# A change to a kernel

A Trainium2 kernel in raw Bass. Each change is traced through the code before it is run; then its result is given, and at the end why.

## The inputs

From the reference program:

~~~python
kernel_name = 'mk_xattn_ffn_d1_seqx_r8_38d9ca'
~~~

The reference program's inputs, by name, type and shape:

~~~text
x: float32 [8, 256, 256]
ctx_2048: float32 [8, 1601, 256]
L0_xattn_W_fc: float32 [256, 256]
L0_xattn_b_fc: float32 [256]
L0_xattn_W_q: float32 [256, 256]
L0_xattn_b_q: float32 [256]
L0_xattn_W_k: float32 [256, 256]
L0_xattn_b_k: float32 [256]
L0_xattn_W_v: float32 [256, 256, 1, 1]
L0_xattn_b_v: float32 [256]
L0_ffn_gate_w: float32 [256, 8]
L0_ffn_base_gate_up: float32 [256, 1024]
L0_ffn_base_down: float32 [512, 256]
L0_ffn_expert_gate_up: float32 [8, 256, 1024]
L0_ffn_expert_down: float32 [8, 512, 256]
~~~

## The kernel

This version passes the check below. Parts that the changes do not touch are left out, as marked.

~~~python
from contextlib import ExitStack
import concourse.bass as bass
# ... lines 3 to 8 stand in the diff
P = 128
B = 8
NQ = 256
NK = 1601
D = 256
KC = D // P
H = 16
DH = D // H
PAIRS = H // 2
EPS = 1e-5
QT = NQ // P
KT = -(-NK // P)
VS = DH + 1
VW = H * VS + 32 - VS
CHUNKS = [(0, NQ)] + [(o, 256) for o in range(0, NK - 65, 256)] + [(NK - 66, 66)]
NCH = len(CHUNKS)
RANGES = [(0, 402), (402, 400), (802, 400), (NK - 400, 400)]
# ... lines 26 to 33 stand in the diff
        chunk += [("fc", c), ("proj", c - 1), ("val", c - 1)]
    chunk += [("proj", NCH - 1), ("val", NCH - 1)]
    score = [("score", n) for n in range(len(RANGES) * HQ)]
    need = [next(c for c in range(1, NCH) if min(CHUNKS[c][0] + CHUNKS[c][1], NK) >= o + w) for o, w in RANGES]
    steps = [[] for _ in range(STEPS + 1)]
    done, nc_, ns_ = {}, 0, 0
    for s in range(STEPS - 3):
        if s % KT == 2 and s > KT:
            steps[s].append(("out", s // KT - 1))
        while nc_ < len(chunk) and nc_ <= s * CHUNK_RATE:
            steps[s].append(chunk[nc_])
            done[chunk[nc_]] = s
            nc_ += 1
        quota = min(-(-(len(score) - ns_) // (STEPS - 3 - s)), MOST) if s >= 10 else 0
        for _ in range(quota):
            c = need[min(ns_, len(score) - 1) // HQ]
# ... lines 50 to 58 left out
UNITS = [u for step in SIDE for u in step]
NU = len(UNITS)
UNIT_AT = {u: n for n, u in enumerate(UNITS)}
BANKS = 3
# ... lines 63 to 67 left out
def units_before(n, phase, bank=None):
# ... lines 69 to 71 left out
def units_until(b, n, phase, bank=None):
# ... lines 73 to 82 left out
def setup(nc, t, x, weights, w_q, b_v):
    with ExitStack() as tmp:
        wraw = tmp.enter_context(nc.sbuf_tensor("wraw", [P, 3, KC, D], F32))
        xall = tmp.enter_context(nc.sbuf_tensor("xall", [P, B * QT, D], F32))
        stats = tmp.enter_context(nc.sbuf_tensor("stats", [P, B * QT, 6], F32))
        mv = tmp.enter_context(nc.sbuf_tensor("mv", [P, B * QT, 2], F32))
        half = tmp.enter_context(nc.sbuf_tensor("half", [P, B * QT], F32))
        vare = tmp.enter_context(nc.sbuf_tensor("vare", [P, B * QT], F32))
        w_in = [tmp.enter_context(nc.semaphore(f"w_in{i}")) for i in range(3)]
        x_all_in = tmp.enter_context(nc.semaphore("x_all_in"))
        small_in = tmp.enter_context(nc.semaphore("small_in"))
        w_hi_done = tmp.enter_context(nc.semaphore("w_hi_done"))
        w_lo_done = tmp.enter_context(nc.semaphore("w_lo_done"))
        stats_done = tmp.enter_context(nc.semaphore("stats_done"))
        var_done = tmp.enter_context(nc.semaphore("var_done"))
        rstd_done = tmp.enter_context(nc.semaphore("rstd_done"))
        set_done = tmp.enter_context(nc.semaphore("set_done"))
        ones_done = tmp.enter_context(nc.semaphore("ones_done"))
        with nc.Block() as block:
            @block.sync
            def _(sp):
                sp.dma_start(xall[:, :, :], x.rearrange("b (t p) d -> p (b t) d", p=P)).then_inc(x_all_in, 16)
                for i, w in enumerate(weights):
                    sp.dma_start(wraw[:, i, :, :], w.rearrange("(c p) n -> p c n", p=P)).then_inc(w_in[i], 16)
# ... lines 107 to 109 left out
                sp.dma_start(t.bv[:, :], b_v.partition_broadcast(P)).then_inc(small_in, 16)
                sp.dma_start(t.wq[:, :, :], w_q.rearrange("(c p) n -> p c n", p=P)).then_inc(small_in, 16)
                sp.wait_ge(small_in, 16 * (len(t.bias_in) + 2))
            @block.gpsimd
            def _(pool):
                pool.memset(t.ident[:, :], 0.0).then_inc(set_done, 1)
                pool.memset(half[:, :], -0.5).then_inc(set_done, 1)
                pool.wait_ge(set_done, 1)
                pool.affine_select(out=t.ident[:, :], in_=t.ident[:, :], compare_op=ALU.not_equal, fill=1.0,
                                   base=0, pattern=[[-1, P]], channel_multiplier=1).then_inc(set_done, 1)
# ... lines 120 to 128 left out
                pool.tensor_tensor(t.rstd[:, :], vare[:, :], half[:, :], ALU.pow).then_inc(rstd_done, 1)
# ... lines 130 to 132 left out
            def _(dve):
                dve.wait_ge(x_all_in, 16)
                for i in range(B * QT):
                    dve.bn_stats(stats[:, i, :], xall[:, i, :]).then_inc(stats_done, 1)
                dve.wait_ge(stats_done, B * QT)
                for i in range(B * QT):
                    dve.bn_aggr(mv[:, i, :], stats[:, i, :]).then_inc(stats_done, 1)
                dve.wait_ge(stats_done, 2 * B * QT)
                dve.tensor_scalar(vare[:, :], mv[:, :, 1], EPS, None, ALU.add).then_inc(var_done, 1)
                dve.tensor_copy(t.mean[:, :], mv[:, :, 0]).then_inc(var_done, 1)
                for i in range(3):
                    dve.wait_ge(w_hi_done, i + 1)
                    dve.tensor_tensor(t.wlo[:, i, :, :], wraw[:, i, :, :], t.whi[:, i, :, :].bitcast(F32),
                                      ALU.subtract).then_inc(w_lo_done, 1)
# ... lines 147 to 149 left out
            def _(act):
                for i in range(3):
                    act.wait_ge(w_in[i], 16)
                    act.activation(t.whi[:, i, :, :], wraw[:, i, :, :], ACT.Copy).then_inc(w_hi_done, 1)
def attention(nc, t, x, ctx_t, x1):
    with ExitStack() as ctx:
        def sb(name, shape, dt):
            return ctx.enter_context(nc.sbuf_tensor(name, shape, dt))
        def sem(name):
            return ctx.enter_context(nc.semaphore(name))
# ... lines 160 to 167 left out
        xn = fc
# ... lines 169 to 176 left out
        st = [ctx.enter_context(nc.psum_tensor(f"st{i}", [P, 4 * NQ], F32)) for i in range(2)]
        acc = ctx.enter_context(nc.psum_tensor("acc", [P, 512], F32))
        side = [ctx.enter_context(nc.psum_tensor(f"side{i}", [P, 512], F32)) for i in range(BANKS)]
# ... lines 180 to 195 left out
        exp_done = sem("exp_done")
# ... lines 197 to 201 left out
        def after(eng, s, value, first):
            if not first:
                eng.wait_ge(s, value)
# ... lines 205 to 208 left out
        def pe_unit(pe, b, par, n, phase):
            kind, c = UNITS[n]
            bank = side[n % BANKS]
            after(pe, side_free[n % BANKS], units_until(b, n, phase, n % BANKS), phase == "alone" and
                  units_before(n, phase, n % BANKS) == 0)
            if kind == "turn":
                pe.wait_ge(xn_done, QT * b + QT)
                for q in range(QT):
                    mm = pe.transpose(bank[:, q * P:(q + 1) * P], xn[:, q, c * P:(c + 1) * P], t.ident[:, :])
            elif kind == "resid":
                unit_out(pe, b, UNIT_AT["fc", 0], phase)
                for q in range(QT):
                    for k in range(KC):
                        mm = pe.transpose(bank[:, q * D + k * P:q * D + (k + 1) * P],
                                          fc[:, k, q * P:(q + 1) * P], t.ident[:, :])
            elif kind == "proj" and c == 0:
                for m in range(KC):
                    for k in range(KC):
                        mm = pe.matmul(bank[:, m * 256:m * 256 + NQ], t.wq[:, k, m * P:(m + 1) * P], fc[:, k, :],
                                       start=(k == 0), stop=(k == KC - 1))
            elif kind in ("fc", "proj"):
# ... lines 230 to 236 left out
                for m in range(KC):
                    i = 0
                    for k in range(KC):
                        for wt, mov in ((t.whi, hi), (t.whi, lo), (t.wlo, hi)):
                            mm = pe.matmul(bank[:, m * 256:m * 256 + w], wt[:, wi, k, m * P:(m + 1) * P],
# ... lines 242 to 338 left out
        def dve_dup(dve, b, par, c):
# ... lines 340 to 342 left out
            else:
                o, w = CHUNKS[c]
                lead = chunk_lead(c)
                src, dst = t.kst[par][0:32, :, o + lead:o + w], t.kst[par][64:96, :, o + lead:o + w]
            dve.tensor_copy(dst, src.bitcast(F32)).then_inc(dup_done, 1)
        def dve_unit(dve, b, par, n, phase):
            kind, c = UNITS[n]
            bank, free = side[n % BANKS], side_free[n % BANKS]
# ... lines 351 to 379 left out
        def dve_normalise_input(dve, b, par):
            dve.wait_ge(x_in, 16 * (b + 1))
            for q in range(QT):
                mean, rstd = t.mean[:, bass.ds(QT * b + q, 1)], t.rstd[:, bass.ds(QT * b + q, 1)]
# ... lines 384 to 405 left out
        def sp_load_x(sp, b, par, first):
            after(sp, x1_out, 16 * (b - 1), first)
            sp.dma_start(res[par][:, :, :], x[b].rearrange("(t p) d -> p t d", p=P)).then_inc(x_in, 16)
# ... lines 409 to 414 left out
        def sp_stack(sp, b, par, c, phase):
            sp.wait_ge(phi_done, NCH * b + c + 1)
            for part, g in ((phi, 0), (plo, 2 if c == 0 else 1)):
                if part is plo:
                    unit_out(sp, b, UNIT_AT["proj", c], phase)
                for p in range(4):
                    if c == 0:
                        for j in range(2):
                            dst = t.qst[par][32 * g + 16 * j:32 * g + 16 * j + 16, p::4, j * NQ:(j + 1) * NQ]
                            src = part[32 * p + 16 * j:32 * p + 16 * j + 16, :, 0:NQ]
                            sp.dma_start(dst.bitcast(F32), src.bitcast(F32)).then_inc(stack_in, 16)
                    else:
                        o, w = CHUNKS[c]
                        lead = chunk_lead(c)
                        dst = t.kst[par][32 * g:32 * g + 32, p::4, o + lead:o + w]
                        src = part[32 * p:32 * p + 32, :, lead:w]
                        sp.dma_start(dst.bitcast(F32), src.bitcast(F32)).then_inc(stack_in, 16)
        def pe_scores(pe, b, par, s, first):
            g, kt = divmod(s, KT)
            rows = key_tile(kt)[2]
# ... lines 435 to 437 left out
            for i in range(2):
                mm = pe.matmul(st[s % 2][0:rows, i * 2 * NQ:(i + 1) * 2 * NQ],
                               t.kst[par][0:97, 2 * g + i, kt * P:kt * P + rows],
                               t.qst[par][0:97, 2 * g + i, :], start=True, stop=True)
            mm.then_inc(st_full, 1)
        def pe_values(pe, b, par, s, first):
            g, kt = divmod(s, KT)
            rows = key_tile(kt)[2]
            pe.wait_ge(exp_done, STEPS * b + s + 1)
            if kt == 0:
                after(pe, acc_out, GROUPS * b + g, first and g == 0)
            for j in range(4):
                h = 4 * g + j
                mm = pe.matmul(acc[32 * j:32 * j + 32, 0:NQ], t.v[par][0:rows, kt, VS * h:VS * h + 32],
                               prob[s % 2][0:rows, j * NQ:(j + 1) * NQ], start=(kt == 0), stop=(kt == KT - 1))
            mm.then_inc(pv_done, 1)
        def dve_acc_out(dve, b, g, first):
            dve.wait_ge(pv_done, STEPS * b + KT * (g + 1))
            after(dve, x1_ready, GROUPS * b + g, first and g == 0)
            dve.tensor_copy(accsb[:, :], acc[:, 0:NQ]).then_inc(acc_out, 1)
        def dve_normalise(dve, b, par, n, phase):
# ... lines 459 to 463 left out
            dve.tensor_tensor(att, o[:, :, :, 0:DH], rec[:, :, :].unsqueeze(3).broadcast_to([P, QT, 4, DH]),
                              ALU.mult).then_inc(side_free[n % BANKS], 1)
# ... lines 466 to 469 left out
        def sp_store(sp, b, par):
            sp.wait_ge(x1_ready, GROUPS * (b + 1))
            sp.dma_start(x1[b].rearrange("(t p) d -> p t d", p=P), res[par][:, :, :]).then_inc(x1_out, 16)
# ... lines 473 to 483 left out
        with nc.Block() as block:
            @block.sync
            def _(sp):
                def body(b, par, first, last):
                    if not last:
                        sp_load_x(sp, b + 1, 1 - par, first)
                        sp_side(sp, b + 1, 1 - par, "beside")
                    sp_store(sp, b, par)
# ... lines 492 to 494 left out
                sp.wait_ge(x1_out, 16 * B)
# ... lines 496 to 503 left out
            def _(act):
                def body(b, par, first, last):
                    for s in range(STEPS):
                        rows = key_tile(s % KT)[2]
                        act.wait_ge(st_full, STEPS * b + s + 1)
                        after(act, pv_done, STEPS * b + s - 1, first and s < 2)
                        act.activation(prob[s % 2][0:rows, :], st[s % 2][0:rows, :], ACT.Exp,
                                       scale=float(DH) ** -0.5).then_inc(exp_done, 1)
                        for n in units_of(s, last):
                            act_unit(act, b + 1, 1 - par, n, phase_of(last))
# ... lines 514 to 517 left out
            def _(dve):
                def body(b, par, first, last):
                    if not last:
                        dve_normalise_input(dve, b + 1, 1 - par)
                    for s in range(STEPS + 1):
                        g, kt = divmod(s, KT)
                        if s == STEPS:
                            dve_acc_out(dve, b, GROUPS - 1, first)
                        elif kt == 1 and g > 0:
                            dve_acc_out(dve, b, g - 1, first)
                        for n in units_of(s, last):
                            dve_unit(dve, b + 1, 1 - par, n, phase_of(last))
# ... lines 530 to 532 left out
                batches(dve, body)
            @block.tensor
            def _(pe):
                def body(b, par, first, last):
                    for s in range(STEPS + 1):
                        if s < STEPS:
                            pe_scores(pe, b, par, s, first)
                        units = units_of(s, last)
                        before = len(units) // 2
                        for n in units[:before]:
                            pe_unit(pe, b + 1, 1 - par, n, phase_of(last))
                        if s > 0:
                            pe_values(pe, b, par, s - 1, first)
                        for n in units[before:]:
                            pe_unit(pe, b + 1, 1 - par, n, phase_of(last))
                for n in ALONE:
                    pe_unit(pe, 0, 0, n, "alone")
# ... lines 550 to 595 stand in the diff
        xnt_done = sem("xnt_done")
        logit_full = sem("logit_full")
        lt_done = sem("lt_done")
# ... lines 599 to 648 stand in the diff
                def link(op):
                    links[0] += 1
                    op.then_inc(chain, 1)
                    dve.wait_ge(chain, links[0])
                dve.wait_ge(y_in, 16)
                for i in range(T):
                    dve.bn_stats(stats[:, i, :], y[:, i, :]).then_inc(st_done, 1)
                dve.wait_ge(st_done, T)
                for i in range(T):
                    dve.bn_aggr(mv[:, i, :], stats[:, i, :]).then_inc(st_done, 1)
                dve.wait_ge(st_done, 2 * T)
# ... lines 660 to 679 stand in the diff
                                          pr[:, :, 0:e], ALU.is_gt)
                    op = dve.tensor_tensor(beats[:, :, e, e:E], pr[:, :, e:e + 1].broadcast_to([P, T, E - e]),
                                           pr[:, :, e:E], ALU.is_ge)
# ... lines 683 to 731 stand in the diff
                    pe.wait_ge(n_done, i + 1)
# ... lines 733 to 739 stand in the diff
                pe.wait_ge(xnt_done, T)
                for c in range(TC):
                    if c >= 2:
                        pe.wait_ge(lt_done, c - 1)
                    for k in range(KC):
                        mm = pe.matmul(pu[c % 2][0:E, :], gw[:, k, :], xnt[:, k, c * TW:(c + 1) * TW],
                                       start=(k == 0), stop=(k == KC - 1))
                    mm.then_inc(logit_full, 1)
                pe.wait_ge(lt_done, TC)
# ... lines 749 to 775 stand in the diff
    with ExitStack() as ctx:
        def sb(name, shape, dt):
            return ctx.enter_context(nc.sbuf_tensor(name, shape, dt))
        t = Kept()
        t.kst = [sb(f"kst{i}", [P, PAIRS, NK], F32R) for i in range(2)]
        t.qst = [sb(f"qst{i}", [P, PAIRS, 2 * NQ], F32R) for i in range(2)]
        t.v = [sb(f"v{i}", [P, KT, VW], F32) for i in range(2)]
        t.whi = sb("whi", [P, 3, KC, D], F32R)
        t.wlo = sb("wlo", [P, 3, KC, D], F32R)
        t.wq = sb("wq", [P, KC, D], F32)
        t.bias = sb("bias", [P, 3, KC], F32)
        t.bias_in = [b_fc, b_q, b_k]
        t.bv = sb("bv", [P, D], F32)
        t.ident = ident
        t.mean = sb("mean", [P, B * QT], F32)
        t.rstd = sb("rstd", [P, B * QT], F32)
        setup(nc, t, x, [w_fc, w_k, w_v], w_q, b_v)
        attention(nc, t, x, ctx_t, x1)
def program(nc, x, ctx_t, w_fc, b_fc, w_q, b_q, w_k, b_k, w_v, b_v, gate_w, gate_up, down, out):
    x1 = nc.dram_tensor("x1", [B, NQ, D], F32).ap()
    with nc.sbuf_tensor("ident", [P, P], F32) as ident:
        attend(nc, x, ctx_t, w_fc, b_fc, w_q, b_q, w_k, b_k, w_v, b_v, x1, ident)
        ffn(nc, ident, x1, gate_w, gate_up, down, out)
def kernel(**inputs):
# ... lines 800 to 803 left out
    arrays = {
        "x": a["x"],
        "ctx_t": np.ascontiguousarray(a["ctx_2048"].transpose(0, 2, 1)),
        "w_fc": np.ascontiguousarray(a["L0_xattn_W_fc"].T), "b_fc": a["L0_xattn_b_fc"],
# ... lines 808 to 821 left out
~~~

## The check

Each version is built for the chip and then run in the instruction-level simulator with its race detector on. The run must end, and the outputs must be finite and agree with the reference within bounds. A version can fail by a data race, a semaphore race, a deadlock, NaN or inf, wrong values, a read of memory that it has not written, or a refusal by the build. The simulator fills memory that was never written with NaN and refuses most reads of bytes that still belong to an earlier tile. The race detector takes semaphore waits and drains, with what follows from them, as order. Queue order serves between TensorE's matmuls and transposes, except in the row-tile case below; on another engine it does not order a compute instruction's write after an earlier compute instruction's read, whatever the distance. It also counts as data races, when nothing orders them, two engines on one PSUM bank and 32-partition quadrant, reads included; two matmuls from different row tiles of one tiling mode into one bank and quadrant; and two Pool instructions in which different Q7 cores both read or both write the same 16 partitions, the cores being counted from each operand's start partition. A wait on an engine's compute instruction covers its earlier compute instructions. Most reads of SBUF or PSUM bytes last written under another tensor's name are refused, padding included.

## Change 1, to the kernel above

~~~diff
--- before.py
+++ after.py
@@ -3,6 +3,8 @@
 from concourse import mybir
 F32 = mybir.dt.float32
 F32R = mybir.dt.float32r
+I32 = mybir.dt.int32
+U32 = mybir.dt.uint32
 ALU = mybir.AluOpType
 ACT = mybir.ActivationFunctionType
 AX = mybir.AxisListType
@@ -26,8 +28,8 @@
 HQ = H * QT
 GROUPS = 4
 STEPS = GROUPS * KT
-CHUNK_RATE = 0.7
-MOST = 6
+CHUNK_RATE = 0.75
+MOST = 5
 def side_order():
     chunk = [("turn", 0), ("turn", 1), ("fc", 0), ("resid", 0), ("proj", 0), ("fc", 1)]
     for c in range(2, NCH):
@@ -550,46 +552,88 @@
                 batches(pe, body)
 I = 512
 E = 8
+TOP = 2
 FT = I // P
-T = B * NQ // P
+N = B * NQ
+T = N // P
 TW = 512
-TC = B * NQ // TW
+TC = N // TW
+SLOT_TILES = -(-(TOP * N // P + E - 1) // 4) * 4
+RING = 4
+ROUNDS = SLOT_TILES // RING
+ROW = D + 2
+WE = KC * 2 * I + FT * D
+WD = KC * 2 * I
 def ffn(nc, ident, x1, gate_w, gate_up, down, out):
+    slot_x = nc.dram_tensor("slot_x", [SLOT_TILES * P, ROW], F32).ap()
+    part = nc.dram_tensor("part", [TOP * N + SLOT_TILES * P, D], F32).ap()
     with ExitStack() as ctx:
-        def sb(name, shape, dt):
+        def sb(name, shape, dt=F32):
             return ctx.enter_context(nc.sbuf_tensor(name, shape, dt))
         def sem(name):
             return ctx.enter_context(nc.semaphore(name))
-        y = sb("y", [P, T, D], F32)
-        stats = sb("stats2", [P, T, 6], F32)
-        mv = sb("mv2", [P, T, 2], F32)
-        vare = sb("vare2", [P, T], F32)
-        half = sb("half2", [P, T], F32)
-        rstd = sb("rstd2", [P, T], F32)
-        xn = sb("xn2", [P, 2, D], F32)
-        xnt = sb("xnt", [P, KC, T * P], F32)
-        gw = sb("gw", [P, KC, E], F32)
-        lt = sb("lt", [E, T * P], F32)
-        top = sb("top", [P, T], F32)
-        ex = sb("ex", [P, T, E], F32)
-        pr = sb("pr", [P, T, E], F32)
-        beats = sb("beats", [P, T, E, E], F32)
-        rank = sb("rank", [P, T, E], F32)
-        comb = sb("comb", [P, T, E + 1], F32)
-        wgu = [sb(f"wgu{i}", [P, KC, 2 * I], F32) for i in range(2)]
-        wdn = [sb(f"wdn{i}", [P, FT, D], F32) for i in range(2)]
-        sil = [sb(f"sil{i}", [P, TW], F32) for i in range(2)]
-        h = [sb(f"h{i}", [P, FT, TW], F32) for i in range(2)]
-        pg = [ctx.enter_context(nc.psum_tensor(f"pg{i}", [P, TW], F32)) for i in range(2)]
-        pu = [ctx.enter_context(nc.psum_tensor(f"pu{i}", [P, TW], F32)) for i in range(2)]
-        py = [ctx.enter_context(nc.psum_tensor(f"py{i}", [P, D], F32)) for i in range(4)]
+        def bank(name):
+            return ctx.enter_context(nc.psum_tensor(name, [P, 512], F32))
+        y = sb("y", [P, T, D])
+        rows = sb("rows", [P, T, ROW])
+        xnt = sb("xnt", [P, KC, N])
+        wall = sb("wall", [P, E * WE])
+        wb = sb("wb", [P, WE])
+        h = sb("h", [P, FT, TW])
+        sil = [sb(f"sil{i}", [P, TW]) for i in range(2)]
+        zeros = sb("zeros", [P, D])
+        unused = sb("unused", [P, SLOT_TILES, 2])
+        gw = sb("gw", [P, KC, E])
+        lt = h[0:E, :, :].rearrange("p a b -> p (a b)")
+        stats = sb("stats2", [P, T, 6])
+        mv = sb("mv2", [P, T, 2])
+        vare = sb("vare2", [P, T])
+        held = sb("held", [1, 1])
+        half = sb("half2", [P, T])
+        rstd = sb("rstd2", [P, T])
+        top = sb("top", [P, T])
+        ex = sb("ex", [P, T, E])
+        pr = sb("pr", [P, T, E])
+        beats = sb("beats", [P, T, E, E])
+        rank = sb("rank", [P, T, E])
+        sel = sb("sel", [P, T, E])
+        comb = sb("comb", [P, T, E])
+        below = sb("below", [P, P])
+        ones = sb("ones", [P, P])
+        scan = [sb(f"scan{i}", [P, T, E]) for i in range(2)]
+        count = sb("count", [P, E])
+        iota16 = sb("iota16", [P, T])
+        tiles = [sb(f"tiles{i}", [P, E]) for i in range(2)]
+        iota40 = sb("iota40", [1, SLOT_TILES])
+        ends = sb("ends", [1, SLOT_TILES, E])
+        expert_f = sb("expert_f", [1, SLOT_TILES])
+        expert = sb("expert", [1, SLOT_TILES], I32)
+        slot = sb("slot", [P, T, E])
+        pick = sb("pick", [P, T, E])
+        slot_f = sb("slot_f", [P, T, TOP])
+        slots = sb("slots", [P, T, TOP], U32)
+        weight = sb("weight", [P, T, TOP])
+        goal = sb("goal", [P, T, TOP], U32)
+        xg = [sb(f"xg{i}", [P, ROW]) for i in range(RING)]
+        xgt = [sb(f"xgt{i}", [P, KC, P]) for i in range(2)]
+        sg = sb("sg", [P, I])
+        hg = sb("hg", [P, I])
+        hgt = sb("hgt", [P, FT, P])
+        yg = [sb(f"yg{i}", [P, D]) for i in range(RING)]
+        first_part = wall[:, 0:T * D].rearrange("p (t d) -> p t d", d=D)
+        second_part = wall[:, T * D:2 * T * D].rearrange("p (t d) -> p t d", d=D)
+        pg = [bank(f"pg{i}") for i in range(2)]
+        pu = [bank(f"pu{i}") for i in range(2)]
+        py = [bank(f"py{i}") for i in range(4)]
         y_in = sem("y_in")
         gw_in = sem("gw_in")
-        w_in = [sem("ew_in0"), sem("ew_in1")]
+        wb_in = sem("wb_in")
+        wall_in = sem("wall_in")
+        empty_out = sem("empty_out")
+        consts = sem("consts")
         out_done = sem("out_done")
         st_done = sem("st_done")
         v_done = sem("v_done")
-        half_done = sem("half_done")
         r_done = sem("r_done")
         n_done = sem("n_done")
         turned = sem("turned")
@@ -599,50 +643,109 @@
         lt_turned = sem("lt_turned")
         chain = sem("chain")
         sub_done = sem("sub_done")
-        exp_done = sem("gate_exp_done")
-        comb_done = sem("comb_done")
+        gate_exp = sem("gate_exp")
+        sel_done = sem("sel_done")
+        count_full = sem("count_full")
+        expert_done = sem("expert_done")
+        rows_ready = sem("rows_ready")
+        rows_out = sem("rows_out")
         g_full = sem("g_full")
         sil_done = sem("sil_done")
         h_done = sem("h_done")
         y_full = sem("y_full")
         y_done = sem("y_done")
+        xg_in = [sem(f"xg_in{i}") for i in range(RING)]
+        xg_turned = sem("xg_turned")
+        xgt_done = sem("xgt_done")
+        gate_full = sem("gate_full")
+        up_full = sem("up_full")
+        sg_done = sem("sg_done")
+        hg_done = sem("hg_done")
+        hg_turned = sem("hg_turned")
+        hgt_done = sem("hgt_done")
+        yg_full = sem("yg_full")
+        yg_done = sem("yg_done")
+        yg_out = [sem(f"yg_out{i}") for i in range(RING)]
+        part_in = sem("part_in")
+        sum_done = sem("sum_done")
         def after(eng, s, value, first):
             if not first:
                 eng.wait_ge(s, value)
-        def experts(eng, body):
-            body(0, 0, True)
-            body(1, 1, False)
-            with eng.Fori(1, E // 2) as i:
-                body(2 * i, 0, False)
-                body(2 * i + 1, 1, False)
-            body(E, 0, False)
+        def before(i, r):
+            return (i, r - 1) if r else (i - 1, RING - 1)
+        def behind(i, r):
+            return (i, r + 1) if r + 1 < RING else (i + 1, 0)
+        def slot_tiles(eng, body):
+            for r in range(RING):
+                body(0, r, True)
+            with eng.Fori(1, ROUNDS) as i:
+                for r in range(RING):
+                    body(i, r, False)
         with nc.Block() as block:
             @block.sync
             def _(sp):
                 sp.dma_start(y[:, :, :], x1.rearrange("b (t p) d -> p (b t) d", p=P)).then_inc(y_in, 16)
                 sp.dma_start(gw[:, :, :], gate_w.rearrange("(k p) e -> p k e", p=P)).then_inc(gw_in, 16)
-                def load(e, par, first):
-                    after(sp, y_full, T * (e - 1), first)
-                    sp.dma_start(wgu[par][:, :, :], gate_up[e].rearrange("(k p) n -> p k n", p=P))\
-                      .then_inc(w_in[par], 16)
-                    sp.dma_start(wdn[par][:, :, :], down[e].rearrange("(k p) n -> p k n", p=P))\
-                      .then_inc(w_in[par], 16)
-                load(0, 0, True)
-                load(1, 1, True)
-                with sp.Fori(1, E // 2) as i:
-                    load(2 * i, 0, False)
-                    load(2 * i + 1, 1, False)
-                load(E, 0, False)
-                sp.wait_ge(y_done, (E + 1) * T)
-                sp.dma_start(out.rearrange("b (t p) d -> p (b t) d", p=P), y[:, :, :]).then_inc(out_done, 16)
-                sp.wait_ge(out_done, 16)
+                sp.wait_ge(consts, 6)
+                sp.dma_start(slot_x.rearrange("(t p) r -> p t r", p=P)[:, :, 0:D],
+                             zeros[:, :].unsqueeze(1).broadcast_to([P, SLOT_TILES, D])).then_inc(empty_out, 16)
+                sp.dma_start(slot_x.rearrange("(t p) r -> p t r", p=P)[:, :, D:ROW], unused[:, :, :])\
+                  .then_inc(empty_out, 16)
+                def load(w, e, s):
+                    sp.dma_start(w[:, 0:WD].rearrange("p (k n) -> p k n", k=KC),
+                                 gate_up[e].rearrange("(k p) n -> p k n", p=P)).then_inc(s, 16)
+                    sp.dma_start(w[:, WD:WE].rearrange("p (k n) -> p k n", k=FT),
+                                 down[e].rearrange("(k p) n -> p k n", p=P)).then_inc(s, 16)
+                load(wb, E, wb_in)
+                for e in range(E):
+                    load(wall[:, e * WE:(e + 1) * WE], e, wall_in)
+                sp.wait_ge(rows_out, 16 * TOP * T)
+                def body(i, r, first):
+                    after(sp, yg_out[r], 16 * i, first)
+                    sp.dma_start(xg[r][:, :], slot_x[bass.ds((RING * i + r) * P, P), :]).then_inc(xg_in[r], 16)
+                slot_tiles(sp, body)
+                for r in range(RING):
+                    sp.wait_ge(yg_out[r], 16 * ROUNDS)
+                for a, o in ((first_part, 0), (second_part, N)):
+                    sp.dma_start(a, part[o:o + N, :].rearrange("(t p) d -> p t d", p=P)).then_inc(part_in, 16)
+                for k in range(4):
+                    sp.wait_ge(sum_done, k + 1)
+                    sp.dma_start(out.rearrange("b (t p) d -> p (b t) d", p=P)[:, 4 * k:4 * k + 4, :],
+                                 y[:, 4 * k:4 * k + 4, :]).then_inc(out_done, 16)
+                sp.wait_ge(out_done, 64)
             @block.gpsimd
             def _(pool):
-                pool.memset(half[:, :], -0.5).then_inc(half_done, 1)
-                pool.memset(comb[:, :, E:E + 1], 1.0).then_inc(half_done, 1)
-                pool.wait_ge(half_done, 1)
+                pool.memset(held[:, :], 0.0)
+                pool.memset(half[:, :], -0.5).then_inc(consts, 1)
+                pool.memset(ones[:, :], 1.0).then_inc(consts, 1)
+                pool.memset(zeros[:, :], 0.0).then_inc(consts, 1)
+                pool.memset(unused[:, :, :], 0.0).then_inc(consts, 1)
+                pool.wait_ge(consts, 4)
+                pool.affine_select(out=below[:, :], in_=ones[:, :], compare_op=ALU.is_gt, fill=0.0,
+                                   base=0, pattern=[[1, P]], channel_multiplier=-1).then_inc(consts, 1)
+                pool.iota(unused[:, :, 1:2].bitcast(U32), [[P, SLOT_TILES], [1, 1]], base=TOP * N,
+                          channel_multiplier=1).then_inc(consts, 1)
+                pool.iota(iota16[:, :], [[P, T]], base=0, channel_multiplier=0,
+                          allow_small_or_imprecise_dtypes=True).then_inc(consts, 1)
+                pool.iota(iota40[:, :], [[1, SLOT_TILES]], base=0, channel_multiplier=0,
+                          allow_small_or_imprecise_dtypes=True).then_inc(consts, 1)
+                pool.iota(goal[:, :, :], [[P, T], [N, TOP]], base=0, channel_multiplier=1).then_inc(consts, 1)
                 pool.wait_ge(v_done, 1)
                 pool.tensor_tensor(rstd[:, :], vare[:, :], half[:, :], ALU.pow).then_inc(r_done, 1)
+                pool.wait_ge(empty_out, 32)
+                for k in range(TOP):
+                    pool.wait_ge(rows_ready, k + 1)
+                    for t in range(T):
+                        pool.indirect_dma_start(
+                            out=slot_x, out_offset=bass.IndirectOffsetOnAxis(ap=slots[:, t, k:k + 1], axis=0),
+                            in_=rows[:, t, :], in_offset=None).then_inc(rows_out, 16)
+                def body(i, r, first):
+                    pool.wait_ge(yg_done, RING * i + r + 1)
+                    pool.tensor_tensor(held[:, :], held[:, :], held[:, :], ALU.add)
+                    pool.indirect_dma_start(
+                        out=part, out_offset=bass.IndirectOffsetOnAxis(ap=xg[r][:, D + 1:D + 2].bitcast(U32), axis=0),
+                        in_=yg[r][:, :], in_offset=None).then_inc(yg_out[r], 16)
+                slot_tiles(pool, body)
             @block.vector
             def _(dve):
                 links = [0]
@@ -660,20 +763,18 @@
                 dve.tensor_scalar(vare[:, :], mv[:, :, 1], EPS, None, ALU.add).then_inc(v_done, 1)
                 dve.wait_ge(r_done, 1)
                 for i in range(T):
-                    if i >= 2:
-                        dve.wait_ge(turned, i - 1)
-                    dve.tensor_scalar(xn[:, i % 2, :], y[:, i, :], mv[:, i, 0:1], rstd[:, i:i + 1],
+                    dve.tensor_scalar(rows[:, i, 0:D], y[:, i, :], mv[:, i, 0:1], rstd[:, i:i + 1],
                                       ALU.subtract, ALU.mult).then_inc(n_done, 1)
                 dve.wait_ge(lt_turned, 1)
                 logits = pg[0][:, 0:T * E].rearrange("p (t e) -> p t e", e=E)
+                def by_token(a):
+                    return a[:, :].unsqueeze(2).broadcast_to([P, T, E])
                 link(dve.tensor_reduce(top[:, :], logits, AX.X, ALU.max))
-                dve.tensor_tensor(ex[:, :, :], logits, top[:, :].unsqueeze(2).broadcast_to([P, T, E]),
-                                  ALU.subtract).then_inc(sub_done, 1)
-                dve.wait_ge(exp_done, 1)
+                dve.tensor_tensor(ex[:, :, :], logits, by_token(top), ALU.subtract).then_inc(sub_done, 1)
+                dve.wait_ge(gate_exp, 1)
                 link(dve.tensor_reduce(top[:, :], ex[:, :, :], AX.X, ALU.add))
                 link(dve.reciprocal(top[:, :], top[:, :]))
-                link(dve.tensor_tensor(pr[:, :, :], ex[:, :, :], top[:, :].unsqueeze(2).broadcast_to([P, T, E]),
-                                       ALU.mult))
+                link(dve.tensor_tensor(pr[:, :, :], ex[:, :, :], by_token(top), ALU.mult))
                 for e in range(E):
                     if e > 0:
                         dve.tensor_tensor(beats[:, :, e, 0:e], pr[:, :, e:e + 1].broadcast_to([P, T, e]),
@@ -683,49 +784,134 @@
                 link(op)
                 link(dve.tensor_reduce(rank[:, :, :], beats[:, :, :, :].rearrange("p t a b -> p t b a"), AX.X,
                                        ALU.add))
-                link(dve.scalar_tensor_tensor(comb[:, :, 0:E], in0=rank[:, :, :], scalar=2.5, in1=pr[:, :, :],
-                                              op0=ALU.is_lt, op1=ALU.mult))
-                link(dve.tensor_reduce(top[:, :], comb[:, :, 0:E], AX.X, ALU.add))
+                dve.tensor_scalar(sel[:, :, :], rank[:, :, :], TOP + 0.5, None, ALU.is_lt).then_inc(sel_done, 1)
+                dve.wait_ge(sel_done, 1)
+                link(dve.tensor_tensor(comb[:, :, :], sel[:, :, :], pr[:, :, :], ALU.mult))
+                link(dve.tensor_reduce(top[:, :], comb[:, :, :], AX.X, ALU.add))
                 link(dve.reciprocal(top[:, :], top[:, :]))
-                link(dve.tensor_tensor(comb[:, :, 0:E], comb[:, :, 0:E],
-                                       top[:, :].unsqueeze(2).broadcast_to([P, T, E]), ALU.mult))
-                dve.wait_ge(half_done, 2)
-                def body(e, par, first):
-                    for c in range(TC):
-                        n = TC * e + c
-                        for f in range(FT):
-                            dve.wait_ge(sil_done, FT * n + f + 1)
-                            if f == 0:
-                                after(dve, y_full, 4 * (n - 1), first and c < 2)
-                            dve.tensor_tensor(h[c % 2][:, f, :], sil[f % 2][:, :], pu[f % 2][:, :],
-                                              ALU.mult).then_inc(h_done, 1)
-                        for q in range(4):
-                            t = 4 * c + q
-                            dve.wait_ge(y_full, 4 * n + q + 1)
-                            w = comb[:, t, :][:, bass.ds(e, 1)]
-                            dve.scalar_tensor_tensor(y[:, t, :], in0=py[q][:, :], scalar=w, in1=y[:, t, :],
-                                                     op0=ALU.mult, op1=ALU.add).then_inc(y_done, 1)
-                experts(dve, body)
+                link(dve.tensor_tensor(comb[:, :, :], comb[:, :, :], by_token(top), ALU.mult))
+                dve.wait_ge(count_full, 1)
+                total = pg[1][:, T * E:2 * T * E].rearrange("p (t e) -> p t e", e=E)
+                within = pg[1][:, 0:T * E].rearrange("p (t e) -> p t e", e=E)
+                link(dve.tensor_copy(scan[0][:, :, :], total))
+                a, step = 0, 1
+                while step < T:
+                    dve.tensor_copy(scan[1 - a][:, 0:step, :], scan[a][:, 0:step, :])
+                    link(dve.tensor_tensor(scan[1 - a][:, step:T, :], scan[a][:, step:T, :],
+                                           scan[a][:, 0:T - step, :], ALU.add))
+                    a, step = 1 - a, 2 * step
+                upto = scan[a]
+                link(dve.tensor_copy(count[:, :], upto[:, T - 1, :]))
+                link(dve.tensor_tensor(pick[:, :, :], count[:, :].unsqueeze(1).broadcast_to([P, T, E]),
+                                       iota16[:, :].unsqueeze(2).broadcast_to([P, T, E]), ALU.is_gt))
+                link(dve.tensor_reduce(tiles[0][:, :], pick[:, :, :].rearrange("p t e -> p e t"), AX.X, ALU.add))
+                b, step = 0, 1
+                while step < E:
+                    dve.tensor_copy(tiles[1 - b][:, 0:step], tiles[b][:, 0:step])
+                    link(dve.tensor_tensor(tiles[1 - b][:, step:E], tiles[b][:, step:E], tiles[b][:, 0:E - step],
+                                           ALU.add))
+                    b, step = 1 - b, 2 * step
+                ended = tiles[b]
+                link(dve.tensor_tensor(ends[:, :, :], iota40[:, :].unsqueeze(2).broadcast_to([1, SLOT_TILES, E]),
+                                       ended[0:1, :].unsqueeze(1).broadcast_to([1, SLOT_TILES, E]), ALU.is_ge))
+                link(dve.tensor_reduce(expert_f[:, :], ends[:, :, :], AX.X, ALU.add))
+                dve.tensor_scalar(expert[:, :], expert_f[:, :], float(E - 1), None, ALU.min).then_inc(expert_done, 1)
+                link(dve.tensor_tensor(slot[:, :, :], within, upto[:, :, :], ALU.add))
+                link(dve.tensor_tensor(slot[:, :, :], slot[:, :, :], total, ALU.subtract))
+                link(dve.scalar_tensor_tensor(slot[:, :, 1:E], in0=ended[:, 0:E - 1].unsqueeze(1)
+                                              .broadcast_to([P, T, E - 1]), scalar=float(P),
+                                              in1=slot[:, :, 1:E], op0=ALU.mult, op1=ALU.add))
+                for k in range(TOP):
+                    for src, dst in ((slot, slot_f), (comb, weight)):
+                        link(dve.scalar_tensor_tensor(pick[:, :, :], in0=rank[:, :, :], scalar=float(k + 1),
+                                                      in1=src[:, :, :], op0=ALU.is_equal, op1=ALU.mult))
+                        link(dve.tensor_reduce(dst[:, :, k], pick[:, :, :], AX.X, ALU.add))
+                link(dve.tensor_copy(slots[:, :, :], slot_f[:, :, :]))
+                for k in range(TOP):
+                    after(dve, rows_out, 16 * T * k, k == 0)
+                    link(dve.tensor_copy(rows[:, :, D:D + 1], weight[:, :, k:k + 1]))
+                    dve.tensor_copy(rows[:, :, D + 1:D + 2].bitcast(U32), goal[:, :, k:k + 1])\
+                       .then_inc(rows_ready, 1)
+                for c in range(TC):
+                    for f in range(FT):
+                        dve.wait_ge(sil_done, FT * c + f + 1)
+                        if f == 0 and c > 0:
+                            dve.wait_ge(y_full, 4 * c)
+                        dve.tensor_tensor(h[:, f, :], sil[f % 2][:, :], pu[f % 2][:, :], ALU.mult).then_inc(h_done, 1)
+                    for q in range(4):
+                        t = 4 * c + q
+                        dve.wait_ge(y_full, 4 * c + q + 1)
+                        dve.tensor_tensor(y[:, t, :], py[q][:, 0:D], y[:, t, :], ALU.add).then_inc(y_done, 1)
+                def scaled(i, r, first):
+                    dve.wait_ge(yg_full, RING * i + r + 1)
+                    after(dve, yg_out[r], 16 * i, first)
+                    dve.tensor_scalar(yg[r][:, :], py[1][:, 0:D], xg[r][:, D:D + 1], None, ALU.mult)\
+                       .then_inc(yg_done, 1)
+                def body(i, r, first):
+                    n = RING * i + r
+                    begin = first and r == 0
+                    dve.wait_ge(sg_done, n + 1)
+                    dve.wait_ge(up_full, n + 1)
+                    after(dve, hg_turned, n, begin)
+                    dve.tensor_tensor(hg[:, :], sg[:, :], pu[0][:, :], ALU.mult).then_inc(hg_done, 1)
+                    if not begin:
+                        scaled(*before(i, r), first)
+                slot_tiles(dve, body)
+                scaled(ROUNDS - 1, RING - 1, False)
+                dve.wait_ge(part_in, 32)
+                for k in range(4):
+                    q = slice(4 * k, 4 * k + 4)
+                    link(dve.tensor_tensor(y[:, q, :], y[:, q, :], first_part[:, q, :], ALU.add))
+                    dve.tensor_tensor(y[:, q, :], y[:, q, :], second_part[:, q, :], ALU.add).then_inc(sum_done, 1)
             @block.scalar
             def _(act):
                 for i in range(T):
                     act.wait_ge(turned, i + 1)
                     act.activation(xnt[:, :, i * P:(i + 1) * P],
-                                   py[i % 4][:, :].rearrange("p (k q) -> p k q", k=KC), ACT.Copy)\
+                                   py[i % 4][:, 0:D].rearrange("p (k q) -> p k q", k=KC), ACT.Copy)\
                        .then_inc(xnt_done, 1)
                 for c in range(TC):
                     act.wait_ge(logit_full, c + 1)
                     act.activation(lt[:, c * TW:(c + 1) * TW], pu[c % 2][0:E, :], ACT.Copy).then_inc(lt_done, 1)
                 act.wait_ge(sub_done, 1)
-                act.activation(ex[:, :, :], ex[:, :, :], ACT.Exp).then_inc(exp_done, 1)
-                def body(e, par, first):
-                    for c in range(TC):
-                        n = TC * e + c
-                        for f in range(FT):
-                            act.wait_ge(g_full, FT * n + f + 1)
-                            after(act, h_done, FT * n + f - 1, first and c == 0 and f < 2)
-                            act.activation(sil[f % 2][:, :], pg[f % 2][:, :], ACT.Silu).then_inc(sil_done, 1)
-                experts(act, body)
+                act.activation(ex[:, :, :], ex[:, :, :], ACT.Exp).then_inc(gate_exp, 1)
+                for c in range(TC):
+                    for f in range(FT):
+                        act.wait_ge(g_full, FT * c + f + 1)
+                        if FT * c + f >= 2:
+                            act.wait_ge(h_done, FT * c + f - 1)
+                        act.activation(sil[f % 2][:, :], pg[f % 2][:, :], ACT.Silu).then_inc(sil_done, 1)
+                def turn_x(i, r, first):
+                    n = RING * i + r
+                    act.wait_ge(xg_turned, n + 1)
+                    after(act, up_full, n - 1, first and r < 2)
+                    act.activation(xgt[r % 2][:, :, :], py[0][:, 0:D].rearrange("p (k q) -> p k q", k=KC), ACT.Copy)\
+                       .then_inc(xgt_done, 1)
+                def turn_h(i, r, first):
+                    n = RING * i + r
+                    act.wait_ge(hg_turned, n + 1)
+                    after(act, yg_full, n, first and r == 0)
+                    act.activation(hgt[:, :, :], pu[1][:, :].rearrange("p (f q) -> p f q", f=FT), ACT.Copy)\
+                       .then_inc(hgt_done, 1)
+                def body(i, r, first, last=False):
+                    n = RING * i + r
+                    begin = first and r == 0
+                    act.wait_ge(gate_full, n + 1)
+                    after(act, hg_done, n, begin)
+                    act.activation(sg[:, :], pg[0][:, :], ACT.Silu).then_inc(sg_done, 1)
+                    if not begin:
+                        turn_h(*before(i, r), first)
+                    if not last:
+                        turn_x(*behind(i, r), first and r + 1 < RING)
+                turn_x(0, 0, True)
+                for r in range(RING):
+                    body(0, r, True)
+                with act.Fori(1, ROUNDS - 1) as i:
+                    for r in range(RING):
+                        body(i, r, False)
+                for r in range(RING):
+                    body(ROUNDS - 1, r, False, r == RING - 1)
+                turn_h(ROUNDS - 1, RING - 1, False)
             @block.tensor
             def _(pe):
                 for i in range(T):
@@ -733,7 +919,7 @@
                     if i >= 4:
                         pe.wait_ge(xnt_done, i - 3)
                     for k in range(KC):
-                        mm = pe.transpose(py[i % 4][:, k * P:(k + 1) * P], xn[:, i % 2, k * P:(k + 1) * P],
+                        mm = pe.transpose(py[i % 4][:, k * P:(k + 1) * P], rows[:, i, k * P:(k + 1) * P],
                                           ident[:, :])
                     mm.then_inc(turned, 1)
                 pe.wait_ge(gw_in, 16)
@@ -749,27 +935,88 @@
                 for i in range(T):
                     mm = pe.transpose(pg[0][:, i * E:(i + 1) * E], lt[:, i * P:(i + 1) * P], ident[0:E, 0:E])
                 mm.then_inc(lt_turned, 1)
-                pe.wait_ge(sub_done, 1)
-                def body(e, par, first):
-                    pe.wait_ge(w_in[par], 16 * (e + 2 - par))
-                    for c in range(TC):
-                        n = TC * e + c
+                pe.wait_ge(sel_done, 1)
+                pe.wait_ge(consts, 5)
+                sel_all = sel[:, :, :].rearrange("p t e -> p (t e)")
+                pe.matmul(pg[1][:, 0:T * E], below[:, :], sel_all, start=True, stop=True)
+                pe.matmul(pg[1][:, T * E:2 * T * E], ones[:, :], sel_all, start=True, stop=True)\
+                  .then_inc(count_full, 1)
+                pe.wait_ge(wb_in, 32)
+                pe.wait_ge(rows_ready, 1)
+                for c in range(TC):
+                    for f in range(FT):
+                        if FT * c + f >= 2:
+                            pe.wait_ge(h_done, FT * c + f - 1)
+                        for dst, o in ((pg[f % 2], f * P), (pu[f % 2], I + f * P)):
+                            for k in range(KC):
+                                mm = pe.matmul(dst[:, :], wb[:, k * 2 * I + o:k * 2 * I + o + P],
+                                               xnt[:, k, c * TW:(c + 1) * TW], start=(k == 0), stop=(k == KC - 1))
+                        mm.then_inc(g_full, 1)
+                    pe.wait_ge(h_done, FT * (c + 1))
+                    for q in range(4):
+                        if c > 0:
+                            pe.wait_ge(y_done, 4 * (c - 1) + q + 1)
                         for f in range(FT):
-                            after(pe, h_done, FT * n + f - 1, first and c == 0 and f < 2)
-                            for dst, o in ((pg[f % 2], f * P), (pu[f % 2], I + f * P)):
-                                for k in range(KC):
-                                    mm = pe.matmul(dst[:, :], wgu[par][:, k, o:o + P],
-                                                   xnt[:, k, c * TW:(c + 1) * TW], start=(k == 0),
-                                                   stop=(k == KC - 1))
-                            mm.then_inc(g_full, 1)
-                        pe.wait_ge(h_done, FT * (n + 1))
-                        for q in range(4):
-                            after(pe, y_done, 4 * (n - 1) + q + 1, first and c == 0)
-                            for f in range(FT):
-                                mm = pe.matmul(py[q][:, :], h[c % 2][:, f, q * P:(q + 1) * P], wdn[par][:, f, :],
-                                               start=(f == 0), stop=(f == FT - 1))
-                            mm.then_inc(y_full, 1)
-                experts(pe, body)
+                            mm = pe.matmul(py[q][:, 0:D], h[:, f, q * P:(q + 1) * P],
+                                           wb[:, WD + f * D:WD + (f + 1) * D], start=(f == 0), stop=(f == FT - 1))
+                        mm.then_inc(y_full, 1)
+                pe.wait_ge(wall_in, 32 * E)
+                pe.wait_ge(expert_done, 1)
+                pe.wait_ge(y_done, T)
+                def weights(n):
+                    return pe.value_load(expert[0:1, bass.ds(n, 1)], min_val=0, max_val=E - 1)
+                def turn_x(i, r, first):
+                    n = RING * i + r
+                    pe.wait_ge(xg_in[r], 16 * (i + 1))
+                    after(pe, xgt_done, n, first and r == 0)
+                    for k in range(KC):
+                        mm = pe.transpose(py[0][:, k * P:(k + 1) * P], xg[r][:, k * P:(k + 1) * P], ident[:, :])
+                    mm.then_inc(xg_turned, 1)
+                def turn_h(i, r, first):
+                    n = RING * i + r
+                    pe.wait_ge(hg_done, n + 1)
+                    after(pe, hgt_done, n, first and r == 0)
+                    for f in range(FT):
+                        mm = pe.transpose(pu[1][:, f * P:(f + 1) * P], hg[:, f * P:(f + 1) * P], ident[:, :])
+                    mm.then_inc(hg_turned, 1)
+                def down_half(i, r, first):
+                    n = RING * i + r
+                    w = weights(n)
+                    pe.wait_ge(hgt_done, n + 1)
+                    after(pe, yg_done, n, first and r == 0)
+                    for f in range(FT):
+                        mm = pe.matmul(py[1][:, 0:D], hgt[:, f, :], wall[:, bass.ds(w * WE + WD + f * D, D)],
+                                       start=(f == 0), stop=(f == FT - 1))
+                    mm.then_inc(yg_full, 1)
+                def up_half(r, w, dst, o, full):
+                    for k in range(KC):
+                        mm = pe.matmul(dst[:, :], xgt[r % 2][:, k, :], wall[:, bass.ds(w * WE + k * 2 * I + o, I)],
+                                       start=(k == 0), stop=(k == KC - 1))
+                    mm.then_inc(full, 1)
+                def body(i, r, first, last=False):
+                    n = RING * i + r
+                    begin = first and r == 0
+                    w = weights(n)
+                    pe.wait_ge(xgt_done, n + 1)
+                    after(pe, sg_done, n, begin)
+                    up_half(r, w, pg[0], 0, gate_full)
+                    if not begin:
+                        turn_h(*before(i, r), first)
+                    up_half(r, w, pu[0], I, up_full)
+                    if not last:
+                        turn_x(*behind(i, r), first and r + 1 < RING)
+                    if not begin:
+                        down_half(*before(i, r), first)
+                turn_x(0, 0, True)
+                for r in range(RING):
+                    body(0, r, True)
+                with pe.Fori(1, ROUNDS - 1) as i:
+                    for r in range(RING):
+                        body(i, r, False)
+                for r in range(RING):
+                    body(ROUNDS - 1, r, False, r == RING - 1)
+                turn_h(ROUNDS - 1, RING - 1, False)
+                down_half(ROUNDS - 1, RING - 1, False)
 class Kept:
     pass
 def attend(nc, x, ctx_t, w_fc, b_fc, w_q, b_q, w_k, b_k, w_v, b_v, x1, ident):
~~~

### Trace

1. Diff, hunk by hunk.
 - I32/U32 are added. CHUNK_RATE goes 0.7 to 0.75 and MOST 6 to 5, so the attention side schedule moves.
 - ffn constants: N=2048, T=16, SLOT_TILES=40, RING=4, ROUNDS=10, ROW=258, WE=3072, WD=2048.
 - ffn buffers: DRAM `slot_x` and `part`; SBUF `rows`, `wall`, `wb`, `h` (aliased by `lt`), `held`, routing tensors, `xg`/`yg` rings; eight PSUM banks; many semaphores.
 - SP: zero-fills `slot_x`, loads weights, runs the ring loads, loads `part`, stores in four slices.
 - Pool: constants, `pow`, row scatter, and a loop with a `held` add and a scatter to `part`.
 - DVE: routing, shared expert, `hg`, scaling, final sums. ACT: copies and Silu. PE: counts, shared expert, 40 slot tiles with `value_load`.

2. Schedule constants. STEPS=4·13=52. Units are placed by `side_order`, and waits count through `units_until` and `units_before`, partly left out. `done` and `need` still place scores after their chunk. The printed part shows no break; its tail is left out.

3. Space. Large items: 16384+16512+16384+98304+12288+8192+4096 = 172160. The rest (`beats` 4096, `xg` 4128, `yg` 4096, `xgt`/`sg`/`hg`/`hgt` 8192, small ones about 10.2 KB, `ident` 512) brings about 203400. Usable is about 208 KiB, so about 9 KiB is left. PSUM is 8 banks of 2 KiB, exactly full.

4. Pool constants. `consts` counts four memsets, then affine 5, `unused` iota 6, `iota16` 7, `iota40` 8, `goal` 9. Affine reads `ones` after `pool.wait_ge(consts, 4)`. SP waits 6 before sending `zeros` and `unused`. Does DVE read `iota16`, `iota40` and `goal` without a wait? It waited `r_done`, and the `pow` stands after all the iotas on Pool, which covers them.

5. Routing values. `below[p][j]` is 1 for j>p, so `within` counts earlier partitions. `total` is the tile count and `upto` its inclusive scan (steps 1, 2, 4, 8, ending in `scan[0]`). `count > 128·i` for i=0..15 sums to ceil(count/128). `ends` counts finished experts and is clipped to 7. Slot = within+upto−total+128·ended[e−1]. Rank starts at 1 because e beats itself by `is_ge`, so `is_equal` k+1 picks ranks 1 and 2. At most 39 tiles are needed of 40. Values agree.

6. PSUM in routing. The logits in `pg[0]` and counts in `pg[1]` are read by DVE before `rows_ready` 1, and PE waits for that before the shared expert overwrites them. The second `start=True` in `pg[1]` clears bits, not data. Each DVE instruction takes one PSUM tensor. `lt` lies in `h`; DVE waited `lt_turned` before writing `h`.

7. Scatter. Empty rows land first (`empty_out` 32). Rows for k=0 go after `rows_ready` 1; DVE rewrites columns D and D+1 only after `rows_out` 256; SP reads after 512. Targets: real rows go to 128t+p+2048k, empty ones to 4096+128t+p, so all are unique. Whether the detector resolves the runtime offsets or takes all of `slot_x` is not shown.

8. Shared expert. c=0: PE writes pg/pu for f=0 and 1, then waits `h_done` 1 and 2. `h` is rewritten after `y_full` 4c, and py after `y_done`. At the end PE waits `y_done` 16, so the slot part starts with free banks.

9. Slot loop, first tiles. PE turn_x(0,0) waits `xg_in[0]` 16; ACT fills `xgt[0]`; gate into `pg[0]`, up into `pu[0]`, turn_x(0,1). Body(0,1): gate waits `xgt_done` 2 and `sg_done` 1; turn_h(0,0) waits `hg_done` 1, which also frees `pu[0]`; then up, turn_x(0,2), and down after `hgt_done` 1. DVE does hg(1) after `hg_turned` 1, then scaled(0,0) after `yg_full` 1. No cycle.

10. Middle and last. At (1,0), DVE scales (0,3) waiting `yg_out[3]` ≥ 0. SP reloads `xg[0]` after `yg_out[0]` 16, whose scatter read both `xg[0]` and `yg[0]`. `xgt[r%2]` waits `up_full` n−1, correct for two slots. Last: body(9,3) skips turn_x, then turn_h and down. `wall` is overwritten by `part` only after every `yg_out` reaches 160, which follows the last matmul. The final sums are linked.

11. `value_load` has bounds 0..7 after `expert_done`; the largest column is 8·3072, which fits. Register pressure on PE cannot be judged from the printed lines.

12. `held`. It starts with `pool.memset(held[:, :], 0.0)`, covered by `consts` 4. Every slot tile then runs:
`pool.wait_ge(yg_done, RING * i + r + 1)`
`pool.tensor_tensor(held[:, :], held[:, :], held[:, :], ALU.add)`
with no increment. Tile 0 reads and writes the word; tile 1 reads and writes the same word. Is there a wait between them that follows from tile 0's add? Tile 1 waits `yg_done` 2, raised by DVE's scaled(0,1). That waited `yg_full` 2, and in the first round it skips `yg_out`. PE's down(0,1) waits `yg_done` 1 and `hgt_done` 2. None of these comes from Pool's tile-0 add or the scatter behind it.

13. Could the scatter's `yg_out[0]` order it? Its first waiter is SP for (1,0), which does not order tile 1 behind tile 0. Both adds use partition 0, hence one Q7 core, and the Trainium skill's GPSIMD page says a core starts its share of the next instruction after finishing its own of the previous one. The stated detector, however, does not take queue order outside TensorE for a compute instruction's write after an earlier compute instruction's read. Tile 1's write of `held` after tile 0's read is such a pair. The same holds for each adjacent pair, in the unrolled round as well as in the `Fori`.

14. Weighing. Data flow, counts, space and bank use close. The one open pair is `held` against itself on Pool; it arises on every schedule and never touches the result. A second, weaker doubt is the sixteen scatters in flight into `slot_x`, of the same kind. The forecast is a data race report, with the reservation that a detector granting same-core Pool order would let the version through.

Verdict before the run: it fails with a data race (chance of passing: 36 in 100).

### Result

The version failed with a data race.

~~~text
RaceCondition: Single-core race (core 0)
READ(held) without proper synchronization with prior op WRITE(held) which is Pool instruction #195, but this READ is only synchronized with Pool instructions through #162.
Prior Instruction I-9574 :  PL TensorTensor wait:S[yg_done]>=1 out=[dt.float32@held_set:[[1, 1], [1, 1]]] in=[dt.float32@held_set:[[1, 1], [1, 1]], dt.float32@held_set:[[1, 1], [1, 1]]] op=AluOpType.add 
Current Instruction I-9579 :  PL TensorTensor wait:S[yg_done]>=2 out=[dt.float32@held_set:[[1, 1], [1, 1]]] in=[dt.float32@held_set:[[1, 1], [1, 1]], dt.float32@held_set:[[1, 1], [1, 1]]] op=AluOpType.add 
~~~

## Trying a fix

Step 12 found this fault. In the message, I-9574 (Pool #195, `wait:S[yg_done]>=1`) is tile 0's add and I-9579 (`>=2`) is tile 1's, synchronized only through Pool #162. The add feeds nothing but the next such add, so the repair removes `held` entirely.

~~~diff
--- before.py
+++ after.py
@@ -589,5 +589,4 @@
         mv = sb("mv2", [P, T, 2])
         vare = sb("vare2", [P, T])
-        held = sb("held", [1, 1])
         half = sb("half2", [P, T])
         rstd = sb("rstd2", [P, T])
@@ -716,5 +715,4 @@
             @block.gpsimd
             def _(pool):
-                pool.memset(held[:, :], 0.0)
                 pool.memset(half[:, :], -0.5).then_inc(consts, 1)
                 pool.memset(ones[:, :], 1.0).then_inc(consts, 1)
@@ -742,5 +740,4 @@
                 def body(i, r, first):
                     pool.wait_ge(yg_done, RING * i + r + 1)
-                    pool.tensor_tensor(held[:, :], held[:, :], held[:, :], ALU.add)
                     pool.indirect_dma_start(
                         out=part, out_offset=bass.IndirectOffsetOnAxis(ap=xg[r][:, D + 1:D + 2].bitcast(U32), axis=0),
~~~

No access to `held` remains, and none of its instructions raised a semaphore, so every count stays. The `yg_done` wait now stands directly before the scatter, whose `yg` and `xg` reads it still orders. Recounting the ring's `yg_out`, `xg_in` and PSUM waits shows no gap. The remaining risk is what the early stop hid: several scatters into `part` in flight, the register-addressed loop, and the final sums. Chance of passing: 88 in 100.

The patched version passed the check.

The run confirms that `held` was the one fault the check saw, and that the ring, the scatters and the final sums pass without it; the patched version was not run on a chip. The patch cures the fault by removing the racing accesses and adds no order. It gives up the per-tile add, whose result nothing but the next such add reads. The three hunks were tested together. An increment on each add, with a Pool wait for it before the next add, would by the check's rule order the pair and keep the add; that version was not run.

## Why change 1 failed

The rule, from the check's text and borne out by the run, is that a Pool compute instruction touching bytes an earlier one wrote needs a drain, or a wait that follows from that writer or from a later Pool compute instruction; queue order does not serve. Before the change `held` did not exist, so nothing needed protecting. By the code no output or address depends on `held`. Both adds sit on partition 0, one Q7 core, which the Trainium skill's GPSIMD page says finishes its share before starting the next. So the report concerns the order that the check demands; the printed code shows no wrong result that would follow from this pair.

The trace in hindsight. The forecast was right, and step 12 decided it. Step 13 argued from "write of `held` after tile 0's read"; that pair exists, but the one reported is the read after tile 0's write, which step 12's chain leaves equally open. Step 3's total recounts to 203428 bytes. Step 2 rested on left-out lines, and step 11 left register pressure open. The patched version keeps the row scatters into `slot_x`, the PE loop with `value_load` and the new schedule constants, so under this check those doubts close.

To carry over. When a scratch word is updated in place by a Pool compute instruction in a loop, check that a drain stands between the trips, or that some wait follows from the previous trip's instruction or from a later Pool compute instruction; a wait on another engine's progress does not order it unless that progress depended on one of these.
